# A change to a kernel

A Trainium2 kernel in raw Bass. Each change is traced through the code before it is run; then its result is given, and at the end why.

## The inputs

From the reference program:

~~~python
kernel_name = 'mk_xattn_ffn_d4_seqx_r8_8577d0'
~~~

The reference program's inputs, by name, type and shape:

~~~text
x: float32 [8, 128, 256]
ctx_2048: float32 [8, 128, 256]
mask_Bx1x2048_fk1: float32 [8, 1, 256]
mask_BxS2_ik0: int32 [8, 128]
L0_xattn_Wh: float32 [2, 128, 128]
L0_xattn_wg_w: float32 [256, 256]
L0_xattn_wo_w: float32 [256, 256]
L0_xattn_gn_gamma: float32 [256]
L0_xattn_gn_beta: float32 [256]
L0_ffn_w_fc: float32 [1024, 256]
L0_ffn_w_proj: float32 [256, 1024]
L1_xattn_Wq: float32 [128, 128]
L1_xattn_bq: float32 [128]
L1_xattn_Wk: float32 [128, 128]
L1_xattn_bk: float32 [128]
L1_xattn_Wv: float32 [128, 128]
L1_xattn_bv: float32 [128]
L1_ffn_weight: float32 [256, 256]
L1_ffn_gate_w: float32 [8, 256]
L1_ffn_A_w: float32 [8, 16, 256]
L1_ffn_B_w: float32 [8, 256, 16]
L2_xattn_Wq: float32 [256, 256]
L2_xattn_Wk: float32 [256, 256]
L2_xattn_Wv: float32 [256, 256]
L2_ffn_w_router: float32 [8, 256]
L2_ffn_wg: float32 [8, 640, 256]
L2_ffn_wu: float32 [8, 640, 256]
L2_ffn_wd: float32 [8, 256, 640]
L2_ffn_sg: float32 [2, 640, 256]
L2_ffn_su: float32 [2, 640, 256]
L2_ffn_sd: float32 [2, 256, 640]
L3_xattn_Wq: float32 [256, 256]
L3_xattn_bq: float32 [256]
L3_xattn_Wk: float32 [256, 256]
L3_xattn_bk: float32 [256]
L3_xattn_Wv: float32 [256, 256]
L3_xattn_bv: float32 [256]
L3_xattn_Wo: float32 [256, 256]
L3_xattn_bo: float32 [256]
L3_xattn_ln_gamma: float32 [256]
L3_xattn_ln_beta: float32 [256]
L3_xattn_residual_scale: float32 []
L3_ffn_gate_w: float32 [8, 256]
L3_ffn_w_gate: float32 [8, 256, 176]
L3_ffn_w_up: float32 [8, 256, 176]
L3_ffn_w_down: float32 [8, 176, 256]
L3_ffn_shgate_w: float32 [256]
L3_ffn_shw_gate: float32 [256, 352]
L3_ffn_shw_up: float32 [256, 352]
L3_ffn_shw_down: float32 [352, 256]
~~~

## The kernel

This version passes the check below. Parts that the changes do not touch are left out, as marked.

~~~python
from contextlib import ExitStack
import numpy as np
import concourse.bass as bass
from concourse import mybir
F32 = mybir.dt.float32
BF16 = mybir.dt.bfloat16
I32 = mybir.dt.int32
U32 = mybir.dt.uint32
ALU = mybir.AluOpType
ACT = mybir.ActivationFunctionType
AX = mybir.AxisListType
B, S, D = 8, 128, 256
P = 128
DC = D // P
N = B * S
HALF = N // 2
# ... lines 17 to 28 left out
L2_H, L2_HD = 32, 8
RMS_EPS = 1e-6
# ... lines 31 to 37 left out
        self.engine, self.semaphore, self.count = engine, semaphore, 0
    def mark(self, instruction):
        self.count += 1
        instruction.then_inc(self.semaphore, 1)
    def settle(self):
        self.engine.wait_ge(self.semaphore, self.count)
def over_batches(row, n=B):
    return row.unsqueeze(1).to_broadcast([row.shape[0], n, row.shape[1]])
def over_last(cols, k):
    return cols.unsqueeze(2).to_broadcast([cols.shape[0], cols.shape[1], k])
# ... lines 48 to 61 left out
def rstd_on_pool(nc, pool, T, var_ready, rstd_ready, n=1):
# ... lines 63 to 82 left out
        self.scale = self.SC[:, 8:12]
# ... lines 84 to 108 left out
def l0_attention(nc, T, sem):
# ... lines 110 to 112 left out
    step, half_set, var_ready, rstd_ready, xn_ready = map(sem, ("l0a_step", "l0a_half_set", "l0a_var", "l0a_rstd", "l0a_xn"))
    ctx_turned, xn_turned, ctxT_ready, xnT_ready = map(sem, ("l0a_ctx_turned", "l0a_xn_turned", "l0a_ctxT", "l0a_xnT"))
    k_mm, q_mm, k_ready, q_ready, v_mm, v_ready = map(sem, ("l0a_k_mm", "l0a_q_mm", "l0a_k", "l0a_q", "l0a_v_mm", "l0a_v"))
# ... lines 116 to 118 left out
    X, PS = T.X, T.PS
    F = Fp8(T)
    WV = T.view(20544, 2048)
    MAGIC = T.view(14336, 2048)
    KT = T.view(0, L0_H * N).rearrange("p (h n) -> p h n", h=L0_H)
# ... lines 124 to 130 left out
    with nc.Block() as block:
        @block.sync
        def _(sp):
            for g in range(2):
                sp.dma_start(T.CTX[:, 4 * g:4 * g + 4, :],
                             T.dram["ctx"][4 * g:4 * g + 4].rearrange("b p d -> p b d")).then_inc(ctx_in, 16)
            sp.dma_start(T.Wh[:, :, :], T.dram["Wh"].rearrange("h d e -> d h e")).then_inc(wh_in, 16)
            sp.dma_start(T.wo[:, :, :], T.dram["wo"].rearrange("(c p) n -> p c n", c=DC)).then_inc(wo_in, 16)
            sp.dma_start(T.wfc[:, :, :], T.dram["wfcT"].rearrange("(c p) n -> p c n", c=DC)).then_inc(T.wfc_in, 16)
            sp.dma_start(T.wproj[:, :, :], T.dram["wprojT"].rearrange("(c p) n -> p c n", c=L0_FC)).then_inc(T.wproj_in, 16)
            sp.dma_start(T.slot_rows.rearrange("(t p) d -> p t d", p=P),
                         T.slot_zeros.unsqueeze(1).to_broadcast([P, SLOT_TILES, D])).then_inc(slots_zeroed, 16)
            sp.wait_ge(slots_zeroed, 16)
        @block.scalar
        def _(act):
# ... lines 146 to 173 left out
            for k in range(2 * DC):
                act.wait_ge(wy_turned, k + 1)
                nc.scalar.activation(WYT[:, k // 2, (k % 2) * HALF:(k % 2 + 1) * HALF], PS[:, 4 + k, :],
                                     ACT.Copy).then_inc(wyT_ready, 1)
# ... lines 178 to 183 stand in the diff
            nc.gpsimd.tensor_copy(T.ident16[:, :], T.ident[:, :]).then_inc(half_set, 1)
            pool.wait_ge(half_set, 2)
            rstd_on_pool(nc, pool, T, var_ready, rstd_ready, 2)
# ... lines 187 to 315 left out
def l0_ffn(nc, T, sem):
    step, var_ready, rstd_ready, xn_ready = map(sem, ("l0f_step", "l0f_var", "l0f_rstd", "l0f_xn"))
# ... lines 318 to 320 left out
    inv_ready, v_ready, h8_ready, proj_mm, x_done = map(sem, ("l0f_inv", "l0f_v", "l0f_h8", "l0f_proj_mm", "l0f_x"))
    X, PS = T.X, T.PS
# ... lines 323 to 328 left out
    F = Fp8(T)
# ... lines 330 to 332 left out
        def _(pool):
            rstd_on_pool(nc, pool, T, var_ready, rstd_ready, 1)
# ... lines 335 to 409 left out
PARTS = 3
# ... lines 411 to 415 left out
POS = D
PC = POS // P
GROUPS = 4
V_PITCH = P + L1_HD
def split_rest(nc, steps, whole, first, second, third, done):
    steps.mark(nc.vector.tensor_tensor(whole, whole, first, ALU.subtract))
    steps.settle()
    steps.mark(nc.vector.tensor_copy(second, whole))
    steps.settle()
    nc.vector.tensor_tensor(third, whole, second, ALU.subtract).then_inc(done, 1)
def l1_attention(nc, T, sem):
    step, var_ready, rstd_ready, xn_ready = map(sem, ("l1a_step", "l1a_var", "l1a_rstd", "l1a_xn"))
    w_in, mask_in, mask_turned, mask_ready, const_ready = map(sem, ("l1a_w_in", "l1a_mask_in", "l1a_mask_turned", "l1a_mask", "l1a_const"))
    k_mm, q_mm, v_mm, k_copied, q_copied, v_ready = map(sem, ("l1a_k_mm", "l1a_q_mm", "l1a_v_mm", "l1a_k_copied", "l1a_q_copied", "l1a_v"))
    k_split, q_split = map(sem, ("l1a_k_split", "l1a_q_split"))
    stack_in = [sem(f"l1a_stack_in{n}") for n in range(4)]
    k_written, q_written = sem("l1a_k_written"), [sem(f"l1a_q_written{n}") for n in range(4)]
# ... lines 433 to 439 stand in the diff
    at = [0]
    def take(cols, dt=F32):
        v = T.view(at[0], cols)
        at[0] += cols
        return v if dt == F32 else v.bitcast(dt)
# ... lines 445 to 452 left out
    Q = T.XN[:, :, :].rearrange("p b t -> p (b t)")
    KP = [take(B * POS // 2, BF16) for _ in range(PARTS)]
    QP = [take(B * POS // 2, BF16) for _ in range(PARTS)]
    STACK_COLS = L1_H * POS // 2
# ... lines 457 to 465 stand in the diff
    NEGF = ring[:, 0:B * POS]
    MX = take(B * L1_H * PC).rearrange("p (b k) -> p b k", b=B)
    MT = take(2 * P).rearrange("p (r t) -> p r t", r=2)
# ... lines 469 to 475 stand in the diff
    LEAD = STEPS_B + 4
    LAG = 2
    SCALE = float(L1_HD) ** -0.5
    with nc.Block() as block:
        @block.sync
        def _(sp):
# ... lines 482 to 487 left out
            def write_parts(parts, scratch, b, written):
                for i in range(PARTS):
                    sp.dma_start(scratch[b, i].rearrange("d h t -> h d t"),
                                 parts[i][:, b * POS:(b + 1) * POS]).then_inc(written, 16)
            def load_stacks(b):
# ... lines 493 to 495 left out
                for m in range(PARTS):
                    rows = slice(PARTS * L1_HD * m, PARTS * L1_HD * (m + 1))
# ... lines 498 to 530 left out
        def _(pool):
            rstd_on_pool(nc, pool, T, var_ready, rstd_ready)
            pool.wait_ge(rstd_ready, 1)
# ... lines 534 to 541 stand in the diff
                nc.gpsimd.tensor_tensor(ATT[:, b % 2, :], ATT[:, b % 2, :], MASKB[:, b, :], ALU.mult).then_inc(att_ready, 1)
                pool.wait_ge(att_ready, b + 1)
                nc.gpsimd.tensor_tensor(X[:, b, :], X[:, b, :], ATT[:, b % 2, :], ALU.add).then_inc(x_done, 1)
            pool.wait_ge(x_done, B)
# ... lines 546 to 637 left out
        def _(dve):
# ... lines 639 to 644 left out
            for p in range(4):
                dve.wait_ge(k_copied, 2 * p + 2)
                cols = slice(p * 512, (p + 1) * 512)
                split_rest(nc, steps, K[:, cols], KP[0][:, cols], KP[1][:, cols], KP[2][:, cols], k_split)
            for p in range(4):
                dve.wait_ge(q_copied, 2 * p + 2)
                cols = slice(p * 512, (p + 1) * 512)
# ... lines 652 to 658 stand in the diff
            for n in range(B * PC):
                dve.wait_ge(v_mm, n + 1)
# ... lines 661 to 663 left out
                target = VZ[n][:, :].rearrange("p (g x) -> p g x", x=V_PITCH)[:, :, 0:P].rearrange("p g (j r) -> p g j r", r=32)[:, :, :, 0:L1_HD]
# ... lines 665 to 720 left out
    steps.mark(nc.vector.scalar_tensor_tensor(out=R.scores, in0=R.onehot[:, 0], scalar=-1e30, in1=R.scores,
                                              op0=ALU.mult, op1=ALU.add))
    steps.settle()
    first_max(nc, steps, R.scores, R.top[:, 1, :], R.onehot[:, 1], R.tie, R.priority)
def combine(nc, steps, R, out, scale, done):
# ... lines 726 to 732 left out
    nc.vector.tensor_tensor(out, R.onehot[:, 0], R.onehot[:, 1], ALU.add).then_inc(done, 1)
def softmax_weights(nc, steps, dve, R, exp_ready):
    dve.wait_ge(exp_ready, 1)
    steps.mark(nc.vector.tensor_scalar(R.weight[:, 0, :], R.gap, 1.0, None, ALU.add))
    steps.settle()
    steps.mark(nc.vector.reciprocal(R.weight[:, 0, :], R.weight[:, 0, :]))
# ... lines 739 to 744 stand in the diff
        self.onehot = take(2 * B * EXPERTS).rearrange("p (k b e) -> p k b e", k=2, b=B)
# ... lines 746 to 751 left out
    def __init__(self, T, at=0):
        self.T, self.at = T, at
    def __call__(self, cols, dt=F32):
# ... lines 755 to 758 left out
def turn_xn(nc, pe, T, xn_ready, xn_turned, bank=0):
    for c in range(DC):
        for b in range(B):
            if c == 0:
                pe.wait_ge(xn_ready, b + 1)
            t = nc.tensor.transpose(T.PS[:, bank + 2 * c + b // 4, (b % 4) * P:(b % 4 + 1) * P],
                                    T.XN[:, b, c * P:(c + 1) * P], T.ident[:, :])
            if b % 4 == 3:
                t.then_inc(xn_turned, 1)
def copy_xnT(nc, act, T, xn_turned, xnT_ready, bank=0):
    for k in range(2 * DC):
        act.wait_ge(xn_turned, k + 1)
        nc.scalar.activation(T.XNT[:, k // 2, (k % 2) * HALF:(k % 2 + 1) * HALF], T.PS[:, bank + k, :],
                             ACT.Copy).then_inc(xnT_ready, 1)
def l1_ffn(nc, T, sem):
    step, var_ready, rstd_ready, xn_ready, xn_turned, xnT_ready = map(sem, ("l1f_step", "l1f_var", "l1f_rstd", "l1f_xn", "l1f_xn_turned", "l1f_xnT"))
    w_in, low_mm, gap_ready, exp_ready, cw_ready = map(sem, ("l1f_w_in", "l1f_low_mm", "l1f_gap", "l1f_exp", "l1f_cw"))
    t_ready, t_turned, tT_ready, out_mm, x_done = map(sem, ("l1f_t", "l1f_t_turned", "l1f_tT", "l1f_out_mm", "l1f_x"))
    X, PS = T.X, T.PS
    ER = EXPERTS * RANK
    LOW = ER + EXPERTS
    take = Arena(T)
# ... lines 781 to 789 left out
    with nc.Block() as block:
        @block.sync
        def _(sp):
# ... lines 793 to 798 stand in the diff
        @block.tensor
        def _(pe):
            turn_xn(nc, pe, T, xn_ready, xn_turned)
            pe.wait_ge(w_in, 48)
            pe.wait_ge(xnT_ready, 4)
# ... lines 804 to 822 left out
        def _(act):
            copy_xnT(nc, act, T, xn_turned, xnT_ready)
            act.wait_ge(gap_ready, 1)
            nc.scalar.activation(R.gap, R.gap, ACT.Exp).then_inc(exp_ready, 1)
            for k in range(2):
                act.wait_ge(t_turned, k + 1)
                nc.scalar.activation(TWT[:, k * HALF:(k + 1) * HALF], PS[:, k, :], ACT.Copy).then_inc(tT_ready, 1)
        @block.vector
        def _(dve):
# ... lines 832 to 844 left out
            for b in range(B):
                nc.vector.tensor_tensor(TW[:, b], low(b)[:, 0:ER].rearrange("p (e r) -> p e r", e=EXPERTS),
                                        over_last(CW[:, b, :], RANK), ALU.mult).then_inc(t_ready, 1)
            for k in range(4):
                dve.wait_ge(out_mm, k + 1)
# ... lines 850 to 856 stand in the diff
            if i == 0:
                sp.wait_ge(whole_ready, side * 2 * DC + 2 * c + 2)
            elif i == 1:
                sp.wait_ge(split_done, side * 2 * DC + 2 * c + 2)
            sp.dma_start(scratch[side, :, i, c * P:(c + 1) * P, :].rearrange("b r t -> r b t"),
                         parts[i][:, c, :].rearrange("p (b t) -> p b t", b=B)).then_inc(written, 16)
def load_stacks(sp, scratch, b, k_stack, q_stack, heads, width, paired, loaded):
    k_rows, q_rows = (scratch[side, b].rearrange("i (d h) t -> i d (h t)", h=heads) for side in range(2))
    at = 0
    for i, n in enumerate(paired):
        rows = slice(at, at + n * width)
        sp.dma_start(k_stack[rows].rearrange("p h t -> p (h t)"), k_rows[0:n].rearrange("i d x -> (i d) x")).then_inc(loaded, 16)
        sp.dma_start(q_stack[rows].rearrange("p h t -> p (h t)"),
                     q_rows[i].unsqueeze(0).to_broadcast([n, width, heads * S])).then_inc(loaded, 16)
# ... lines 871 to 993 stand in the diff
                if b >= 2:
                    pe.wait_ge(x_done, b - 1)
# ... lines 996 to 1092 stand in the diff
                if b >= 2:
                    dve.wait_ge(att_turned, b - 1)
                steps.mark(nc.vector.reciprocal(REC[:, r, :], PS[:, 4 + r, D:2 * D]))
                steps.settle()
                nc.vector.tensor_tensor(ATT[:, r, :], PS[:, 4 + r, 0:D], REC[:, r, :], ALU.mult).then_inc(att_ready, 1)
            def add(b):
# ... lines 1099 to 1108 left out
        self.n_shared, self.cols, self.sigmoid_router = n_shared, cols, sigmoid_router
        self.before, self.slots_after = before, slots_after
# ... lines 1111 to 1116 left out
    step, var_ready, rstd_ready, xn_ready, xn_turned, xnT_ready = map(s, ("step", "var", "rstd", "xn", "xn_turned", "xnT"))
# ... lines 1118 to 1121 left out
    rows_in, written = [s("rows_in0"), s("rows_in1")], [s("written0"), s("written1")]
# ... lines 1123 to 1125 left out
    X, PS = T.X, T.PS
    chunks, starts, cols, pieces, before = shape.chunks, shape.starts, shape.cols, shape.pieces, shape.before
# ... lines 1128 to 1132 left out
    take = Arena(T)
# ... lines 1134 to 1158 left out
    ROWS = lower[:, 0:2 * D].rearrange("p (r d) -> p r d", r=2)
# ... lines 1160 to 1482 left out
def l3_attention(nc, T, sem):
    step, var_ready, rstd_ready, xn_ready, xn_turned, xnT_ready = map(sem, ("l3a_step", "l3a_var", "l3a_rstd", "l3a_xn", "l3a_xn_turned", "l3a_xnT"))
    w_in, small_in, proj_mm, copied, v_mm, v_ready, split_done = map(sem, ("l3a_w_in", "l3a_small_in", "l3a_proj_mm", "l3a_copied", "l3a_v_mm", "l3a_v", "l3a_split"))
    written = [sem("l3a_k_written"), sem("l3a_q_written")]
    BUFS = 2
    stack_in = [sem(f"l3a_stack_in{n}") for n in range(BUFS)]
    score_mm, clip_ready, exp_ready, pv_mm, att_ready, out_mm, delta_ready, x_done = map(sem, ("l3a_score_mm", "l3a_clip", "l3a_exp", "l3a_pv_mm", "l3a_att", "l3a_out_mm", "l3a_delta", "l3a_x"))
    wk_in, beta_added, stacks_zeroed, padded_zeroed, first_ready = map(sem, ("l3a_wk_in", "l3a_beta", "l3a_stacks_zeroed", "l3a_padded_zeroed", "l3a_first"))
    X, PS = T.X, T.PS
    HH = L3_H // 2
    PITCH = P + L3_HD
    ROWS = sum(L3_PAIRED) * L3_HD
    NG = 2
    SCALE = float(L3_HD) ** -0.5
    LIM = SCORE_LIM / SCALE
    take = Arena(T)
    WQ, WK, WV, WO = (take(DC * D).rearrange("p (c o) -> p c o", c=DC) for _ in range(4))
# ... lines 1500 to 1504 left out
    parts = [[take(DC * N // 2, BF16).rearrange("p (c n) -> p c n", c=DC) for _ in range(PARTS)] for _ in range(2)]
    whole = [take(DC * N).rearrange("p (c n) -> p c n", c=DC) for _ in range(2)]
    stacks = take(2 * BUFS * L3_H * S // 2)
    every = stacks.bitcast(BF16).rearrange("p (s h t) -> p s h t", h=L3_H, t=S)
    STK = [[every[:, side * BUFS + n] for n in range(BUFS)] for side in range(2)]
    padded = take((2 * B + 1) * NG * PITCH)
    VZ = [padded[:, n * NG * PITCH:(n + 1) * NG * PITCH] for n in range(2 * B)]
    OZ = padded[:, 2 * B * NG * PITCH:]
    VT = take(2 * D).rearrange("p (r o) -> p r o", r=2)
    CLIP = take(2 * 8 * S).rearrange("p (s h n) -> p s h n", s=2, h=8)
    SLOTS = 4
    E = take(SLOTS * 8 * S).rearrange("p (s h n) -> p s h n", s=SLOTS, h=8)
    REC = take(2 * D).rearrange("p (r d) -> p r d", r=2)
    CT = take(DC * N).rearrange("p (c n) -> p c n", c=DC)
    DELTA = take(B * D).rearrange("p (b d) -> p b d", b=B)
    LAG = 2
    UNITS = 2
    with nc.Block() as block:
# ... lines 1523 to 1621 left out
            def copies(side):
                for k in range(4):
                    act.wait_ge(proj_mm, 4 * side + k + 1)
                    cols = slice((k % 2) * HALF, (k % 2 + 1) * HALF)
                    for target, done in ((parts[side][0], first_ready), (whole[side], copied)):
                        nc.scalar.activation(target[:, k // 2, cols], PS[:, 4 + k, :], ACT.Identity,
                                             bias=BQK[:, 1 - side, k // 2:k // 2 + 1]).then_inc(done, 1)
# ... lines 1629 to 1638 left out
        def _(dve):
# ... lines 1640 to 1651 left out
            def split(side):
                for k in range(4):
                    dve.wait_ge(copied, 4 * side + k + 1)
                    cols = slice((k % 2) * HALF, (k % 2 + 1) * HALF)
                    split_rest(nc, steps, whole[side][:, k // 2, cols], *(parts[side][i][:, k // 2, cols] for i in range(PARTS)), split_done)
# ... lines 1657 to 1707 left out
            for b in range(B):
                nc.vector.scalar_tensor_tensor(out=X[:, b, :], in0=DELTA[:, b, :], scalar=T.rstd[:, b:b + 1],
                                               in1=X[:, b, :], op0=ALU.mult, op1=ALU.add).then_inc(x_done, 1)
# ... lines 1711 to 1717 stand in the diff
    T.slot_results = T.scratch("slot_results", [SLOT_TILES * P, D], F32)
def more_arrays(a, out):
# ... lines 1720 to 1725 left out
    out["l1f_low"] = np.concatenate([a["L1_ffn_A_w"].reshape(EXPERTS * RANK, D).T, a["L1_ffn_gate_w"].T], axis=1)
    out["l1f_b"] = a["L1_ffn_B_w"].transpose(0, 2, 1).reshape(EXPERTS * RANK, D)
# ... lines 1728 to 1733 stand in the diff
    out["l2f_router"] = a["L2_ffn_w_router"].T
    by_row = np.arange(D).reshape(L3_H, L3_HD).T.reshape(D)
# ... lines 1736 to 1749 left out
    out["full_tiles"] = np.tile(P * np.arange(B, dtype=np.float32), EXPERTS)
    out["tile_numbers"] = np.repeat(np.arange(SLOT_TILES, dtype=np.float32), EXPERTS - 1)
SUBLAYERS = [l0_attention, l0_ffn, l1_attention, l1_ffn, l2_attention, l2_ffn, l3_attention, l3_ffn]
# ... lines 1753 to 1758 stand in the diff
    with ExitStack() as ctx:
        def sb(name, shape, dt=F32):
            return ctx.enter_context(nc.sbuf_tensor(name, shape, dt))
        def sem(name):
            return ctx.enter_context(nc.semaphore(name))
        T.X = sb("X", [P, B, D])
        T.XN = sb("XN", [P, B, D])
        T.XNT = sb("XNT", [P, DC, N])
        T.CTX = sb("CTX", [P, B, D])
        T.CTXT = sb("CTXT", [P, DC, N])
        T.ident = sb("ident", [P, P])
        T.ident16 = sb("ident16", [P, P], BF16)
        T.ones = sb("ones", [P, P])
        T.priority = sb("priority", [P, EXPERTS])
        T.bn = sb("bn", [P, B, 6])
        T.mv = sb("mv", [P, B, 2])
        T.vareps = sb("vareps", [P, B])
        T.rstd = sb("rstd", [P, B])
        T.minus_half = sb("minus_half", [P, 2 * P])
        arena = sb("arena", [P, ARENA])
        T.view = lambda at, n: arena[:, at:at + n]
        at = 24576
        T.Wh, T.DnT, T.wg, T.wo, T.gn, T.wfc, T.wproj = (
            T.view(at + a, n * k).rearrange("p (n k) -> p n k", n=n)
# ... lines 1783 to 1788 stand in the diff
        T.scratch = lambda name, shape, dt: nc.dram_tensor(name, shape, dt, kind="Internal").ap()
# ... lines 1790 to 1793 left out
            def _(sp):
                sp.dma_start(T.priority[:, :], T.dram["priority"].unsqueeze(0).to_broadcast([P, EXPERTS])).then_inc(priority_in, 16)
                sp.wait_ge(priority_in, 16)
            @block.vector
            def _(dve):
                nc.vector.memset(T.ones[:, :], 1.0).then_inc(consts_set, 1)
                nc.vector.memset(T.slot_zeros, 0.0).then_inc(consts_set, 1)
                dve.wait_ge(consts_set, 2)
# ... lines 1802 to 1811 left out
            def _(sp):
                for b in range(0, B, 2):
                    sp.dma_start(out[b:b + 2].rearrange("b p d -> p b d"), T.X[:, b:b + 2, :]).then_inc(stored, 16)
                sp.wait_ge(stored, 16 * (B // 2))
# ... lines 1816 to 1837 left out
    dram = {k: nc.dram_tensor("in_" + k, v.shape, mybir.dt.from_np(v.dtype), kind="ExternalInput").ap()
            for k, v in arrays.items()}
# ... lines 1840 to 1843 left out
~~~

## The check

Each version is built for the chip and then run in the instruction-level simulator with its race detector on. The run must end, and the outputs must be finite and agree with the reference within bounds. A version can fail by a data race, a semaphore race, a deadlock, NaN or inf, wrong values, a read of memory that it has not written, or a refusal by the build. The simulator fills memory that was never written with NaN and refuses most reads of bytes that still belong to an earlier tile.

## Change 1, to the kernel above

~~~diff
--- before.py
+++ after.py
@@ -178,6 +178,7 @@
         @block.gpsimd
         def _(pool):
             nc.gpsimd.memset(T.minus_half[:, :], -0.5).then_inc(half_set, 1)
+            nc.gpsimd.memset(T.padded, 0.0).then_inc(T.padded_zeroed, 1)
             pool.wait_ge(half_set, 1)
             pool.wait_ge(ident_in, 16)
             rstd_on_pool(nc, pool, T, var_ready, rstd_ready, 1)
@@ -433,7 +434,7 @@
     maxrow_in = [sem("l1a_maxrow_in0"), sem("l1a_maxrow_in1")]
     probe_mm, probe_read, maxT_ready = map(sem, ("l1a_probe_mm", "l1a_probe_read", "l1a_maxT"))
     score_mm, exp_ready, pv_mm, att_ready, x_done = map(sem, ("l1a_score_mm", "l1a_exp", "l1a_pv_mm", "l1a_att", "l1a_x"))
-    padded_zeroed, const_copied = sem("l1a_padded_zeroed"), sem("l1a_const_copied")
+    const_copied = sem("l1a_const_copied")
     den_read, maskb_in = sem("l1a_den_read"), sem("l1a_maskb_in")
     X, PS = T.X, T.PS
     BUFS = 4
@@ -457,9 +458,7 @@
     stacks = take(2 * BUFS * STACK_COLS)
     every = stacks.bitcast(BF16).rearrange("p (s h t) -> p s h t", h=L1_H, t=POS)
     KS, QS = ([every[:, side * BUFS + n] for n in range(BUFS)] for side in range(2))
-    padded = take((B * PC + 1) * GROUPS * V_PITCH)
-    VZ = [padded[:, n * GROUPS * V_PITCH:(n + 1) * GROUPS * V_PITCH] for n in range(B * PC)]
-    OZ = padded[:, B * PC * GROUPS * V_PITCH:]
+    VZ, OZ = T.padded_tiles[:B * PC], T.padded_tiles[B * PC]
     VT = take(2 * P).rearrange("p (r o) -> p r o", r=2)
     ring = take(4 * GROUPS * POS)
     E = ring.rearrange("p (s j t) -> p s j t", s=4, j=GROUPS)
@@ -469,7 +468,7 @@
     MTP = take(2 * PARTS * P // 2, BF16).rearrange("p (r i t) -> p r i t", r=2, i=PARTS)
     REC = take(2 * POS).rearrange("p (r t) -> p r t", r=2)
     ATT = take(2 * POS).rearrange("p (r t) -> p r t", r=2)
-    assert at[0] <= ARENA, at[0]
+    assert at[0] <= PADDED_AT, at[0]
     STEPS_B = GROUPS * PC
     MK = L1_H * PC
     RING = L1_H + 1
@@ -534,8 +533,6 @@
             nc.gpsimd.memset(stacks[64:BIAS_ROW, 0:STACK_COLS], 0.0).then_inc(const_ready, 1)
             nc.gpsimd.memset(stacks[BIAS_ROW:P, 0:STACK_COLS], TWO_BF16_ONES).then_inc(const_ready, 1)
             pool.wait_ge(const_ready, 2)
-            nc.gpsimd.memset(padded[:, :], 0.0).then_inc(padded_zeroed, 1)
-            pool.wait_ge(padded_zeroed, 1)
             pool.wait_ge(maskb_in, 16)
             for b in range(B):
                 pool.wait_ge(den_read, 2 * b + 2)
@@ -652,7 +649,7 @@
                 split_rest(nc, steps, Q[:, cols], QP[0][:, cols], QP[1][:, cols], QP[2][:, cols], q_split)
             nc.vector.tensor_scalar(NEGROW[0:1, :], NEGF[0:1, :], 1.0, NEG / SCALE, ALU.subtract, ALU.mult).then_inc(mask_ready, 1)
             dve.wait_ge(mask_ready, 2)
-            dve.wait_ge(padded_zeroed, 1)
+            dve.wait_ge(T.padded_zeroed, 1)
             ones_at = OZ[:, :].rearrange("p (g x) -> p g x", x=V_PITCH)[:, :, 0:P].rearrange("p g (j r) -> p g j r", r=32)
             for g in range(GROUPS):
                 steps.mark(nc.vector.memset(ones_at[:, g, :, 0:L1_HD], 1.0))
@@ -739,6 +736,8 @@
     steps.settle()
     steps.mark(nc.vector.tensor_tensor(R.weight[:, 1, :], R.gap, R.weight[:, 0, :], ALU.mult))
     steps.settle()
+def value_blocks(tile, width):
+    return tile.rearrange("p (g x) -> p g x", x=P + width)[:, :, 0:P].rearrange("p g (j r) -> p g j r", r=32)[:, :, :, 0:width]
 class Routing:
     def __init__(self, take, priority):
         self.scores = take(B * EXPERTS).rearrange("p (b e) -> p b e", b=B)
@@ -793,6 +792,9 @@
             sp.dma_start(LOWT[:, :, :], T.dram["l1f_low"].rearrange("(c p) o -> p c o", c=DC)).then_inc(w_in, 16)
             sp.dma_start(WT[:, :, :], T.dram["l1f_w"].rearrange("(c p) o -> p c o", c=DC)).then_inc(w_in, 16)
             sp.dma_start(BT[:, :], T.dram["l1f_b"]).then_inc(w_in, 16)
+            sp.dma_start(T.l2_wkv, T.dram["l2_wkv"].rearrange("(c p) o -> p c o", c=DC)).then_inc(T.l2_w_in, 16)
+            sp.dma_start(T.l2_wq, T.dram["l2_wq"].rearrange("(c p) o -> p c o", c=DC)).then_inc(T.l2_w_in, 16)
+            sp.dma_start(T.l2_heads, T.dram["l2_heads"]).then_inc(T.l2_w_in, 16)
         @block.gpsimd
         def _(pool):
             rstd_on_pool(nc, pool, T, var_ready, rstd_ready)
@@ -850,7 +852,6 @@
                 nc.vector.tensor_tensor(X[:, 2 * k:2 * k + 2, :], X[:, 2 * k:2 * k + 2, :],
                                         PS[:, 4 + k, :].rearrange("p (b d) -> p b d", b=2), ALU.add).then_inc(x_done, 1)
             dve.wait_ge(x_done, 4)
-L2_PAIRED = (3, 3, 3)
 def write_parts(sp, scratch, side, parts, whole_ready, split_done, written):
     for i in range(PARTS):
         for c in range(DC):
@@ -871,123 +872,120 @@
         at += n * width
 def l2_attention(nc, T, sem):
     step, var_ready, rstd_ready, xn_ready, xn_turned, xnT_ready = map(sem, ("l2a_step", "l2a_var", "l2a_rstd", "l2a_xn", "l2a_xn_turned", "l2a_xnT"))
-    w_in, proj_mm, squared, v_ready, proj_read = map(sem, ("l2a_w_in", "l2a_proj_mm", "l2a_squared", "l2a_v", "l2a_proj_read"))
-    v_mm = sem("l2a_v_mm")
-    wq_in, log_ready, stacks_zeroed, padded_zeroed = map(sem, ("l2a_wq_in", "l2a_log", "l2a_stacks_zeroed", "l2a_padded_zeroed"))
-    ms_ready, rms_ready, qk_ready, qk_turned, whole_ready, split_done = map(sem, ("l2a_ms", "l2a_rms", "l2a_qk", "l2a_turned", "l2a_whole", "l2a_split"))
-    written = [sem("l2a_k_written"), sem("l2a_q_written")]
-    BUFS = 4
-    stack_in = [sem(f"l2a_stack_in{n}") for n in range(BUFS)]
+    k_mm, q_mm, v_mm, k_copied, k_squared, q_squared = map(sem, ("l2a_k_mm", "l2a_q_mm", "l2a_v_mm", "l2a_k_copied", "l2a_k_squared", "l2a_q_squared"))
+    sums, ms_ready, log_ready, root_ready = map(sem, ("l2a_sums", "l2a_ms", "l2a_log", "l2a_root"))
+    krms_ready, k_ready, q_ready, k_turned, q_turned, kT_ready = map(sem, ("l2a_krms", "l2a_k", "l2a_q", "l2a_k_turned", "l2a_q_turned", "l2a_kT"))
+    qz_act, qz_dve, v_ready = map(sem, ("l2a_qz_act", "l2a_qz_dve", "l2a_v"))
     score_mm, exp_ready, pv_mm, att_ready, att_turned, x_done = map(sem, ("l2a_score_mm", "l2a_exp", "l2a_pv_mm", "l2a_att", "l2a_att_turned", "l2a_x"))
     X, PS = T.X, T.PS
-    SLOTS = 4
-    HH = L2_H // 2
-    PITCH = P + L2_HD
-    ROWS = PARTS * PARTS * L2_HD
+    NG = 4
+    SLOTS = 2
+    UNITS = DC
+    SCALE = float(L2_HD) ** -0.5
+    WQ, WKV, HEADS = T.l2_wq, T.l2_wkv, T.l2_heads
     take = Arena(T)
-    WQ = take(DC * D).rearrange("p (c o) -> p c o", c=DC)
-    WKV = take(DC * 2 * D).rearrange("p (c o) -> p c o", c=DC)
-    KQ = take(2 * B * D)
-    KN, QN = (KQ[:, n * B * D:(n + 1) * B * D].rearrange("p (b d) -> p b d", b=B) for n in range(2))
-    SQ = take(2 * D).rearrange("p (r d) -> p r d", r=2)
+    KRAW = take(B * D).rearrange("p (b d) -> p b d", b=B)
+    KN = take(B * D).rearrange("p (b d) -> p b d", b=B)
+    QN = take(B * D).rearrange("p (b d) -> p b d", b=B)
+    SQ = take(2 * B * D).rearrange("p (k b d) -> p k b d", k=2, b=B)
     MS = take(2 * B * L2_H).rearrange("p (k b h) -> p k b h", k=2, b=B)
     RMS = take(2 * B * L2_H).rearrange("p (k b h) -> p k b h", k=2, b=B)
-    parts = [[take(DC * N // 2, BF16).rearrange("p (c n) -> p c n", c=DC) for _ in range(PARTS)] for _ in range(2)]
-    whole = take(DC * N).rearrange("p (c n) -> p c n", c=DC)
-    stacks = take(2 * BUFS * L2_H * S // 2)
-    every = stacks.bitcast(BF16).rearrange("p (s h t) -> p s h t", h=L2_H, t=S)
-    KS, QS = ([every[:, side * BUFS + n] for n in range(BUFS)] for side in range(2))
-    padded = take((2 * B + 1) * 4 * PITCH)
-    VZ = [padded[:, n * 4 * PITCH:(n + 1) * 4 * PITCH] for n in range(2 * B)]
-    OZ = padded[:, 2 * B * 4 * PITCH:]
-    E = KQ.rearrange("p (s h n) -> p s h n", s=SLOTS, h=8)
+    NEWTON = take(B * L2_H).rearrange("p (b h) -> p b h", b=B)
+    KT = take(DC * N).rearrange("p (c n) -> p c n", c=DC)
+    QZ = take(DC * NG * N).rearrange("p (c b g t) -> p c b g t", c=DC, b=B, g=NG)
+    E = take(SLOTS * NG * 512).rearrange("p (s j g n) -> p s j g n", s=SLOTS, j=4, g=NG)
     REC = take(2 * D).rearrange("p (r d) -> p r d", r=2)
-    NEWTON = REC[:, 0, :].rearrange("p (b h) -> p b h", b=B)
     ATT = take(2 * D).rearrange("p (r d) -> p r d", r=2)
-    LAG = 2
-    UNITS = 4
-    SCALE = float(L2_HD) ** -0.5
+    assert take.at <= T.l2_at
+    VZ, OZ = T.padded_tiles[:2 * B], T.padded_tiles[2 * B]
+    def halves(h):
+        return slice(4 * h, 4 * h + 4)
     with nc.Block() as block:
-        @block.sync
-        def _(sp):
-            sp.dma_start(WKV[:, :, :], T.dram["l2_wkv"].rearrange("(c p) o -> p c o", c=DC)).then_inc(w_in, 16)
-            sp.dma_start(WQ[:, :, :], T.dram["l2_wq"].rearrange("(c p) o -> p c o", c=DC)).then_inc(wq_in, 16)
-            for side in range(2):
-                write_parts(sp, T.scr_l2, side, parts[side], whole_ready, split_done, written[side])
-            for side in range(2):
-                sp.wait_ge(written[side], 16 * DC * PARTS)
-            sp.wait_ge(stacks_zeroed, 1)
-            for b in range(B):
-                if b >= BUFS:
-                    sp.wait_ge(score_mm, UNITS * (b - BUFS + 1))
-                load_stacks(sp, T.scr_l2, b, KS[b % BUFS], QS[b % BUFS], L2_H, L2_HD, L2_PAIRED, stack_in[b % BUFS])
         @block.gpsimd
         def _(pool):
             rstd_on_pool(nc, pool, T, var_ready, rstd_ready)
-            pool.wait_ge(rstd_ready, 1)
-            nc.gpsimd.memset(padded[:, :], 0.0).then_inc(padded_zeroed, 1)
-            pool.wait_ge(padded_zeroed, 1)
-            nc.gpsimd.memset(stacks[64:P], 0.0).then_inc(stacks_zeroed, 1)
+            for b in range(B):
+                if b % 4 == 0:
+                    pool.wait_ge(krms_ready, b // 4 + 1)
+                    pool.wait_ge(k_copied, 2 * (b // 4) + 2)
+                nc.gpsimd.tensor_tensor(KN[:, b, :].rearrange("p (h d) -> p h d", h=L2_H), KRAW[:, b, :].rearrange("p (h d) -> p h d", h=L2_H),
+                                        over_last(RMS[:, 0, b, :], L2_HD), ALU.mult).then_inc(k_ready, 1)
         @block.tensor
         def _(pe):
-            pe.wait_ge(w_in, 16)
+            pe.wait_ge(T.l2_w_in, 48)
             for b in range(B):
                 for c in range(DC):
                     t = nc.tensor.matmul(PS[:, b // 2, (b % 2) * D:(b % 2 + 1) * D], T.CTXT[:, c, b * S:(b + 1) * S], WKV[:, c, 0:D],
                                          start=(c == 0), stop=(c == DC - 1))
                 if b % 2:
-                    t.then_inc(proj_mm, 1)
-            turn_xn(nc, pe, T, xn_ready, xn_turned, bank=4)
-            pe.wait_ge(xnT_ready, 4)
-            pe.wait_ge(wq_in, 16)
-            for b in range(B):
-                for c in range(DC):
-                    t = nc.tensor.matmul(PS[:, 4 + b // 2, (b % 2) * D:(b % 2 + 1) * D], T.XNT[:, c, b * S:(b + 1) * S], WQ[:, c, :],
-                                         start=(c == 0), stop=(c == DC - 1))
-                if b % 2:
-                    t.then_inc(proj_mm, 1)
-            for side, rows in ((0, KN), (1, QN)):
-                pe.wait_ge(qk_ready, B * (side + 1))
-                for c in range(DC):
-                    for b in range(B):
-                        t = nc.tensor.transpose(PS[:, 4 * side + 2 * c + b // 4, (b % 4) * P:(b % 4 + 1) * P],
-                                                rows[:, b, c * P:(c + 1) * P], T.ident[:, :])
-                        if b % 4 == 3:
-                            t.then_inc(qk_turned, 1)
-            pe.wait_ge(whole_ready, 4)
-            for b in range(B):
-                for c in range(DC):
-                    t = nc.tensor.matmul(PS[:, b // 2, (b % 2) * D:(b % 2 + 1) * D], T.CTXT[:, c, b * S:(b + 1) * S], WKV[:, c, D:2 * D],
-                                         start=(c == 0), stop=(c == DC - 1))
-                if b % 2:
-                    t.then_inc(v_mm, 1)
+                    t.then_inc(k_mm, 1)
+            for h in range(2):
+                for c in range(DC):
+                    for i in range(4):
+                        if c == 0:
+                            pe.wait_ge(xn_ready, 4 * h + i + 1)
+                        t = nc.tensor.transpose(PS[:, 4 + 2 * h + c, i * P:(i + 1) * P], T.XN[:, 4 * h + i, c * P:(c + 1) * P], T.ident[:, :])
+                    t.then_inc(xn_turned, 1)
+            for h in range(2):
+                pe.wait_ge(xnT_ready, 2 * h + 2)
+                for b in range(4 * h, 4 * h + 4):
+                    for c in range(DC):
+                        t = nc.tensor.matmul(PS[:, 4 + b // 2, (b % 2) * D:(b % 2 + 1) * D], T.XNT[:, c, b * S:(b + 1) * S], WQ[:, c, :],
+                                             start=(c == 0), stop=(c == DC - 1))
+                    if b % 2:
+                        t.then_inc(q_mm, 1)
+            def values(p):
+                if p == 0:
+                    pe.wait_ge(kT_ready, 2 * DC)
+                for b in (2 * p, 2 * p + 1):
+                    for c in range(DC):
+                        t = nc.tensor.matmul(PS[:, p, (b % 2) * D:(b % 2 + 1) * D], T.CTXT[:, c, b * S:(b + 1) * S], WKV[:, c, D:2 * D],
+                                             start=(c == 0), stop=(c == DC - 1))
+                t.then_inc(v_mm, 1)
+            def turn_heads(rows, bank, h, turned):
+                for c in range(DC):
+                    for i in range(4):
+                        t = nc.tensor.transpose(PS[:, bank + 2 * h + c, i * P:(i + 1) * P], rows[:, 4 * h + i, c * P:(c + 1) * P], T.ident[:, :])
+                    t.then_inc(turned, 1)
+            for h in range(2):
+                pe.wait_ge(k_ready, 4 * h + 4)
+                pe.wait_ge(k_squared, 4 * h + 4)
+                turn_heads(KN, 0, h, k_turned)
+            values(0)
+            values(1)
+            pe.wait_ge(q_ready, 4)
+            turn_heads(QN, 4, 0, q_turned)
+            values(2)
+            values(3)
+            pe.wait_ge(q_ready, 8)
+            turn_heads(QN, 4, 1, q_turned)
             pe.wait_ge(v_ready, DC * B)
-            pe.wait_ge(whole_ready, 8)
             def scores(n):
-                b, u = n // UNITS, n % UNITS
-                c, g0 = u // 2, 2 * (u % 2)
-                if u == 0:
-                    pe.wait_ge(stack_in[b % BUFS], 16 * 2 * PARTS * (b // BUFS + 1))
-                if n >= 2:
-                    pe.wait_ge(exp_ready, n - 1)
-                for k in range(8):
-                    h = HH * c + 4 * (k % 4) + g0 + k // 4
-                    t = nc.tensor.matmul(PS[:, 2 * (n % 2) + k // 4, (k % 4) * S:(k % 4 + 1) * S],
-                                         KS[b % BUFS][:, h, :], QS[b % BUFS][:, h, :], start=True, stop=True)
+                b, c = n // UNITS, n % UNITS
+                if b % 4 == 0:
+                    pe.wait_ge(qz_act, 4 * (b // 4) + 2 * c + 2)
+                    pe.wait_ge(qz_dve, 4 * (b // 4) + 2 * c + 2)
+                if n:
+                    pe.wait_ge(exp_ready, n)
+                for j in range(4):
+                    rows = slice(32 * j, 32 * j + 32)
+                    t = nc.tensor.matmul(PS[:, j, :], KT[rows, c, b * S:(b + 1) * S], QZ[rows, c, b].rearrange("p g t -> p (g t)"),
+                                         start=True, stop=True)
                 t.then_inc(score_mm, 1)
             def weigh(n):
-                b, u = n // UNITS, n % UNITS
-                c, g0 = u // 2, 2 * (u % 2)
+                b, c = n // UNITS, n % UNITS
                 pe.wait_ge(exp_ready, n + 1)
-                if u == 0 and b >= 2:
+                if n == 0:
+                    pe.wait_ge(qz_act, 8)
+                    pe.wait_ge(qz_dve, 8)
+                if c == 0 and b >= 2:
                     pe.wait_ge(att_ready, b - 1)
                 for half, tile in ((0, VZ[2 * b + c]), (1, OZ)):
-                    for k in range(8):
-                        g, j = g0 + k // 4, k % 4
-                        t = nc.tensor.matmul(PS[32 * j:32 * j + 32, 4 + b % 2, half * D + c * S:half * D + (c + 1) * S],
-                                             tile[:, g * P + 32 * j:g * P + 32 * j + 32], E[:, n % SLOTS, k, :],
-                                             start=(g == 0 and half == 0),
-                                             stop=(g == 3 and half == 1))
+                    for g in range(NG):
+                        for j in range(4):
+                            t = nc.tensor.matmul(PS[32 * j:32 * j + 32, 4 + b % 2, half * D + c * S:half * D + (c + 1) * S],
+                                                 tile[:, g * P + 32 * j:g * P + 32 * j + 32], E[:, n % SLOTS, j, g, :],
+                                                 start=(g == 0 and half == 0), stop=(g == NG - 1 and half == 1))
                 t.then_inc(pv_mm, 1)
             def turn_back(b):
                 pe.wait_ge(att_ready, b + 1)
@@ -996,97 +994,112 @@
                 for c in range(DC):
                     t = nc.tensor.transpose(PS[:, 6 + b % 2, c * P:(c + 1) * P], ATT[:, b % 2, c * S:(c + 1) * S], T.ident[:, :])
                 t.then_inc(att_turned, 1)
-            for n in range(B * UNITS + LAG):
-                if n < B * UNITS:
-                    scores(n)
-                if n >= LAG:
-                    weigh(n - LAG)
+            for n in range(B * UNITS):
+                scores(n)
+                if n:
+                    weigh(n - 1)
                 if n >= 2 * UNITS and n % UNITS == 0:
                     turn_back(n // UNITS - 2)
+            weigh(B * UNITS - 1)
+            turn_back(B - 2)
             turn_back(B - 1)
         @block.scalar
         def _(act):
-            def inverse_root(side):
-                act.wait_ge(ms_ready, side + 1)
-                nc.scalar.activation(RMS[:, side], MS[:, side], ACT.Ln).then_inc(log_ready, 1)
-                act.wait_ge(log_ready, side + 1)
-                nc.scalar.activation(RMS[:, side], RMS[:, side], ACT.Exp, scale=-0.5).then_inc(rms_ready, 1)
-            def squares(side):
-                for b in range(B):
-                    act.wait_ge(proj_mm, 4 * side + b // 2 + 1)
-                    if side or b >= 2:
-                        act.wait_ge(proj_read, B * side + b - 1)
-                    nc.scalar.activation(SQ[:, b % 2, :], PS[:, 4 * side + b // 2, (b % 2) * D:(b % 2 + 1) * D],
-                                         ACT.Square).then_inc(squared, 1)
-            def copies(side):
-                for k in range(4):
-                    act.wait_ge(qk_turned, 4 * side + k + 1)
-                    if side:
-                        act.wait_ge(split_done, k + 1)
-                    cols = slice((k % 2) * HALF, (k % 2 + 1) * HALF)
-                    nc.scalar.activation(parts[side][0][:, k // 2, cols], PS[:, 4 * side + k, :], ACT.Copy)
-                    nc.scalar.activation(whole[:, k // 2, cols], PS[:, 4 * side + k, :], ACT.Copy).then_inc(whole_ready, 1)
-            squares(0)
-            copy_xnT(nc, act, T, xn_turned, xnT_ready, bank=4)
-            inverse_root(0)
-            squares(1)
-            inverse_root(1)
-            copies(0)
-            copies(1)
+            nc.scalar.preload_act_table_set("natural_log_exp_and_others")
+            def inverse_root(side, part, n):
+                act.wait_ge(ms_ready, n + 1)
+                nc.scalar.activation(RMS[:, side, part], MS[:, side, part], ACT.Ln).then_inc(log_ready, 1)
+                act.wait_ge(log_ready, n + 1)
+                nc.scalar.activation(RMS[:, side, part], RMS[:, side, part], ACT.Exp, scale=-0.5).then_inc(root_ready, 1)
+            def masked(h, c, g, done):
+                nc.scalar.activation(QZ[:, c, halves(h), g, :], PS[:, 4 + 2 * h + c, :].rearrange("p (b t) -> p b t", b=4), ACT.Copy,
+                                     scale=HEADS[:, g:g + 1]).then_inc(done, 1)
+            for p in range(4):
+                act.wait_ge(k_mm, p + 1)
+                nc.scalar.activation(KRAW[:, 2 * p:2 * p + 2, :], PS[:, p, :].rearrange("p (b d) -> p b d", b=2), ACT.Copy).then_inc(k_copied, 1)
+                for b in (2 * p, 2 * p + 1):
+                    nc.scalar.activation(SQ[:, 0, b, :], PS[:, p, (b % 2) * D:(b % 2 + 1) * D], ACT.Square).then_inc(k_squared, 1)
+            for k in range(2 * DC):
+                act.wait_ge(xn_turned, k + 1)
+                nc.scalar.activation(T.XNT[:, k % 2, (k // 2) * HALF:(k // 2 + 1) * HALF], PS[:, 4 + k, :], ACT.Copy).then_inc(xnT_ready, 1)
+            inverse_root(0, halves(0), 0)
+            inverse_root(0, halves(1), 1)
+            for b in range(B):
+                act.wait_ge(q_mm, b // 2 + 1)
+                nc.scalar.activation(SQ[:, 1, b, :], PS[:, 4 + b // 2, (b % 2) * D:(b % 2 + 1) * D], ACT.Square).then_inc(q_squared, 1)
+            inverse_root(1, halves(0), 2)
+            for h in range(2):
+                for c in range(DC):
+                    act.wait_ge(k_turned, 2 * h + c + 1)
+                    nc.scalar.activation(KT[:, c, h * HALF:(h + 1) * HALF], PS[:, 2 * h + c, :], ACT.Copy).then_inc(kT_ready, 1)
+            inverse_root(1, halves(1), 3)
+            for h in range(2):
+                for c in range(DC):
+                    act.wait_ge(q_turned, 2 * h + c + 1)
+                    for g in (0, 1):
+                        masked(h, c, g, qz_act)
             for n in range(B * UNITS):
                 act.wait_ge(score_mm, n + 1)
                 if n >= SLOTS:
                     act.wait_ge(pv_mm, n - SLOTS + 1)
-                nc.scalar.activation(E[:, n % SLOTS].rearrange("p (a h) n -> p a (h n)", a=2), PS[:, 2 * (n % 2):2 * (n % 2) + 2, :],
-                                     ACT.Exp, scale=SCALE).then_inc(exp_ready, 1)
+                nc.scalar.activation(E[:, n % SLOTS].rearrange("p j g n -> p j (g n)"), PS[:, 0:4, :], ACT.Exp, scale=SCALE).then_inc(exp_ready, 1)
         @block.vector
         def _(dve):
             steps = Steps(dve, step)
-            ones_at = OZ[:, :].rearrange("p (g x) -> p g x", x=PITCH)[:, :, 0:P].rearrange("p g (j r) -> p g j r", r=32)
-            def mean_squares(side):
-                for b in range(B):
-                    dve.wait_ge(squared, B * side + b + 1)
-                    nc.vector.tensor_reduce(MS[:, side, b, :], SQ[:, b % 2, :].rearrange("p (h d) -> p h d", h=L2_H),
-                                            AX.X, ALU.add).then_inc(proj_read, 1)
-                dve.wait_ge(proj_read, B * (side + 1))
-                nc.vector.tensor_scalar(MS[:, side], MS[:, side], 1.0 / L2_HD, RMS_EPS, ALU.mult, ALU.add).then_inc(ms_ready, 1)
-            def unit_heads(side, target):
-                dve.wait_ge(rms_ready, side + 1)
-                steps.mark(nc.vector.tensor_tensor(NEWTON, RMS[:, side], RMS[:, side], ALU.mult))
-                steps.settle()
-                steps.mark(nc.vector.tensor_tensor(NEWTON, NEWTON, MS[:, side], ALU.mult))
-                steps.settle()
-                steps.mark(nc.vector.tensor_scalar(NEWTON, NEWTON, -0.5, 1.5, ALU.mult, ALU.add))
-                steps.settle()
-                steps.mark(nc.vector.tensor_tensor(RMS[:, side], RMS[:, side], NEWTON, ALU.mult))
-                steps.settle()
-                for b in range(B):
-                    nc.vector.tensor_tensor(target[:, b, :].rearrange("p (d h) -> p h d", h=L2_H),
-                                            PS[:, 4 * side + b // 2, (b % 2) * D:(b % 2 + 1) * D].rearrange("p (h d) -> p h d", h=L2_H),
-                                            over_last(RMS[:, side, b, :], L2_HD), ALU.mult).then_inc(qk_ready, 1)
-            def split(side):
-                for k in range(4):
-                    dve.wait_ge(whole_ready, 4 * side + k + 1)
-                    cols = slice((k % 2) * HALF, (k % 2 + 1) * HALF)
-                    split_rest(nc, steps, whole[:, k // 2, cols], *(parts[side][i][:, k // 2, cols] for i in range(PARTS)), split_done)
+            def mean_squares(side, h, squared):
+                for b in range(4 * h, 4 * h + 4):
+                    dve.wait_ge(squared, b + 1)
+                    nc.vector.tensor_reduce(MS[:, side, b, :], SQ[:, side, b, :].rearrange("p (h d) -> p h d", h=L2_H),
+                                            AX.X, ALU.add).then_inc(sums, 1)
+                dve.wait_ge(sums, B * side + 4 * h + 4)
+                nc.vector.tensor_scalar(MS[:, side, halves(h)], MS[:, side, halves(h)], 1.0 / L2_HD, RMS_EPS, ALU.mult, ALU.add).then_inc(ms_ready, 1)
+            def newton(side, h):
+                dve.wait_ge(root_ready, 2 * side + h + 1)
+                rms, ms, fix = RMS[:, side, halves(h)], MS[:, side, halves(h)], NEWTON[:, halves(h)]
+                steps.mark(nc.vector.tensor_tensor(fix, rms, rms, ALU.mult))
+                steps.settle()
+                steps.mark(nc.vector.tensor_tensor(fix, fix, ms, ALU.mult))
+                steps.settle()
+                steps.mark(nc.vector.tensor_scalar(fix, fix, -0.5, 1.5, ALU.mult, ALU.add))
+                steps.settle()
+                return nc.vector.tensor_tensor(rms, rms, fix, ALU.mult)
+            def unit_queries(h):
+                for b in range(4 * h, 4 * h + 4):
+                    nc.vector.tensor_tensor(QN[:, b, :].rearrange("p (h d) -> p h d", h=L2_H),
+                                            PS[:, 4 + b // 2, (b % 2) * D:(b % 2 + 1) * D].rearrange("p (h d) -> p h d", h=L2_H),
+                                            over_last(RMS[:, 1, b, :], L2_HD), ALU.mult).then_inc(q_ready, 1)
             row_stats(nc, steps, T, lambda b: X[:, b, :], LN_EPS, var_ready)
-            mean_squares(0)
             dve.wait_ge(rstd_ready, 1)
             normalise(nc, T, lambda b: X[:, b, :], lambda b: T.XN[:, b, :], xn_ready)
-            unit_heads(0, KN)
-            mean_squares(1)
-            unit_heads(1, QN)
-            split(0)
-            split(1)
-            dve.wait_ge(padded_zeroed, 1)
-            for g in range(4):
-                steps.mark(nc.vector.memset(ones_at[:, g, :, 0:L2_HD], 1.0))
-            for b in range(B):
-                dve.wait_ge(v_mm, b // 2 + 1)
-                for c in range(DC):
-                    target = VZ[2 * b + c][:, :].rearrange("p (g x) -> p g x", x=PITCH)[:, :, 0:P].rearrange("p g (j r) -> p g j r", r=32)[:, :, :, 0:L2_HD]
-                    nc.vector.tensor_copy(target, PS[:, b // 2, (b % 2) * D + c * P:(b % 2) * D + (c + 1) * P]
-                                          .rearrange("p (j g d) -> p g j d", j=4, g=4)).then_inc(v_ready, 1)
+            mean_squares(0, 0, k_squared)
+            mean_squares(0, 1, k_squared)
+            newton(0, 0).then_inc(krms_ready, 1)
+            newton(0, 1).then_inc(krms_ready, 1)
+            mean_squares(1, 0, q_squared)
+            mean_squares(1, 1, q_squared)
+            for h in range(2):
+                steps.mark(newton(1, h))
+                steps.settle()
+                unit_queries(h)
+            def value_tiles(p):
+                dve.wait_ge(v_mm, p + 1)
+                for b in (2 * p, 2 * p + 1):
+                    for c in range(DC):
+                        nc.vector.tensor_copy(value_blocks(VZ[2 * b + c], L2_HD),
+                                              PS[:, p, (b % 2) * D + c * P:(b % 2) * D + (c + 1) * P]
+                                              .rearrange("p (j g d) -> p g j d", j=4, g=NG)).then_inc(v_ready, 1)
+            def masked(h):
+                for c in range(DC):
+                    dve.wait_ge(q_turned, 2 * h + c + 1)
+                    for g in (2, 3):
+                        nc.vector.tensor_scalar(QZ[:, c, halves(h), g, :], PS[:, 4 + 2 * h + c, :].rearrange("p (b t) -> p b t", b=4),
+                                                HEADS[:, g:g + 1], None, ALU.mult).then_inc(qz_dve, 1)
+            value_tiles(0)
+            value_tiles(1)
+            masked(0)
+            value_tiles(2)
+            value_tiles(3)
+            masked(1)
             def attended(b):
                 dve.wait_ge(pv_mm, UNITS * (b + 1))
                 r = b % 2
@@ -1711,7 +1724,6 @@
             dve.wait_ge(x_done, B)
 def more_tensors(T, sb, sem):
     T.scr_k = T.scratch("scr_k", [B, PARTS, L1_HD, L1_H, POS], BF16)
-    T.scr_l2 = T.scratch("scr_l2", [2, B, PARTS, D, S], BF16)
     T.scr_l3 = T.scratch("scr_l3", [2, B, PARTS, D, S], BF16)
     T.scr_q = T.scratch("scr_q", [B, PARTS, L1_HD, L1_H, POS], BF16)
     T.slot_rows = T.scratch("slot_rows", [SLOT_TILES * P, D], F32)
@@ -1728,6 +1740,7 @@
     kv = np.concatenate([a["L2_xattn_Wk"], a["L2_xattn_Wv"]], axis=0).T
     out["l2_wkv"] = np.concatenate([kv[:, 0::2], kv[:, 1::2]], axis=1)
     out["l2_wq"] = a["L2_xattn_Wq"].T
+    out["l2_heads"] = np.tile(np.repeat(np.eye(4, dtype=np.float32), L2_HD, axis=0), (4, 1))
     out["l2f_gate_up"] = np.concatenate([np.concatenate([a["L2_ffn_wg"], a["L2_ffn_sg"]]).transpose(0, 2, 1),
                                          np.concatenate([a["L2_ffn_wu"], a["L2_ffn_su"]]).transpose(0, 2, 1)], axis=2)
     out["l2f_down"] = np.concatenate([a["L2_ffn_wd"], a["L2_ffn_sd"]]).transpose(0, 2, 1)
@@ -1753,6 +1766,8 @@
 class Tensors:
     pass
 ARENA = 42160
+PADDED_AT = ARENA - D - 16 - (2 * B + 1) * 4 * (P + L2_HD)
+L2_W_AT = PADDED_AT - 3 * DC * D - 4
 def build(nc, dram, out):
     T = Tensors()
     T.dram = dram
@@ -1783,6 +1798,14 @@
             for a, n, k in ((0, L0_H, L0_HD), (256, L0_H, S), (512, DC, D), (1024, DC, D), (1536, 2, D),
                             (2048, DC, L0_F), (4096, L0_FC, D)))
         T.slot_zeros = T.view(ARENA - D, D)
+        T.padded = T.view(PADDED_AT, (2 * B + 1) * 4 * (P + L2_HD))
+        T.padded_tiles = [T.padded[:, n * 4 * (P + L2_HD):(n + 1) * 4 * (P + L2_HD)] for n in range(2 * B + 1)]
+        T.padded_zeroed = sem("padded_zeroed")
+        T.l2_at = L2_W_AT
+        T.l2_wkv = T.view(L2_W_AT, 2 * DC * D).rearrange("p (c o) -> p c o", c=DC)
+        T.l2_wq = T.view(L2_W_AT + 2 * DC * D, DC * D).rearrange("p (c o) -> p c o", c=DC)
+        T.l2_heads = T.view(L2_W_AT + 3 * DC * D, 4)
+        T.l2_w_in = sem("l2_w_in")
         T.wfc_in = sem("wfc_in")
         T.wproj_in = sem("wproj_in")
         T.PS = ctx.enter_context(nc.psum_tensor("PS", [P, BANKS, 512], F32))
~~~

### Trace

1. The diff, in order.
- L0 attention, Pool: memset of `T.padded`, increment of `T.padded_zeroed`.
- L1 attention: its own `padded` and semaphore go; `VZ`, `OZ` come from `T.padded_tiles`; the assert uses `PADDED_AT`; the Pool memset goes; DVE waits on the shared semaphore.
- `value_blocks` is added.
- L1 ffn, SP: three weight DMAs on `T.l2_w_in`.
- `L2_PAIRED`, `scr_l2` and the SP program of L2 go.
- L2 attention is rewritten: `KRAW`, `KN`, `QN`, `SQ`, `KT`, `QZ`, `E`, banks 0-7, new semaphores.
- `l2_heads`, `PADDED_AT`, `L2_W_AT` and the views are added.

2. Addresses, in 4-byte columns. The shared tiles take 17*4*136 = 9248. `PADDED_AT` = 42160-256-16-9248 = 32640, ending at 41888, below `slot_zeros` at 41904. `L2_W_AT` = 31100; 1536 weight columns and 4 head columns end at 32640. The L0 weights start at 24576; the `wfc` slot of 2048 gives L0_F = 1024, so `wproj` is 2048 long from 28672 and ends at 30720. Other L0 views are left out.

3. Does L1 attention fit below 32640? The printed takes are 6144 (parts), 16384 (stacks), 256, 4096, 256, 256, 384, 512 and 512, or 28800, with 16 heads of width 8. That leaves 3840 columns for the takes left out, which the old assert held to 4112. The total cannot be formed; no printed line exceeds the limit.

4. Does L2 fit? 3*2048 + 4096 + 512 + 512 + 256 + 2048 + 8192 + 4096 + 512 + 512 = 26880, below `T.l2_at` = 31100. It fits.

5. Who writes the padded tiles? Pool zeroes them in L0. DVE in L1 waits on `T.padded_zeroed`, writes ones into `OZ` and values into `VZ`; PE reads after those. L2 never zeroes again. L1 uses pitch 136, 4 groups, four blocks of 8 at spacing 32; `value_blocks` with width 8 names the same columns. L2's copies replace L1's values, and the ones remain valid. The weight DMAs stop at 32640. L1 ffn's own takes are partly left out.

6. Are the weights ready? Three DMAs give 48 and PE waits for 48. ACT and DVE read `HEADS` only after `q_turned`, which PE raises later. They are ordered.

7. K path. PE fills banks 0-3. ACT waits `k_mm` p+1, copies and squares. DVE sums after `k_squared`, and ACT's Ln/Exp wait `ms_ready` 1 and 2. Pool waits `krms_ready` 1 and `k_copied` 2 for b=0, then 2 and 4 for b=4; all its operands are SBUF. PE turns half 0 into banks 0,1 after `k_squared` 4, when ACT has read them; half 1 needs 8. `values(0)` waits `kT_ready` 4 before reusing bank 0. Closed.

8. Q path. `XN` turns fill banks 4,5 then 6,7, and ACT's k maps to c = k%2, half k//2, matching. Q matmuls of half h wait `xnT_ready` 2 or 4. DVE reads Q only after `mean_squares(1, 1)`, hence after `q_squared` 8, so ACT is off those banks. PE turns half 0 after `q_ready` 4, half 1 after 8.

9. Is `NEWTON` reused without order? `newton(0, 0)`'s last op reads half 0 and `newton(1, 0)` overwrites it. Between them DVE waits for later ops of its own (`steps.settle`, `sums`). The kernel already lets a later increment cover an earlier op: L3's `split` reads `parts[side][0]` after only `copied`. Closed.

10. Can the startup chain deadlock? ACT order: K squares, XNT copies, roots 0 and 1, Q squares, root 2, KT copies, root 3. Roots 2 and 3 need `ms_ready` 3 and 4, both issued by DVE before it waits `root_ready` 3. KT copies need `k_turned`, fed by Pool from `krms_ready` 2, already raised. `newton(1, 1)` waits `root_ready` 4, needing only those. No cycle.

11. The masked queries. `l2_heads` is one where (p%32)//8 == g. ACT writes g=0,1 and DVE g=2,3, disjoint parts of `QZ`. Both read bank 4+2h+c after the same `q_turned`, and nothing orders the two reads. The Trainium skill's PSUM page says a ScalarE read with a VectorE read of one bank and quadrant raises a collision on the chip. They are two reads of unchanging data, so there is no data hazard; whether the check counts read with read is not shown. may come later through its value copies, but no wait guarantees that. This stays an open risk.

12. Scores. Row tile j reads partitions 32j to 32j+31 and writes bank j alone, 512 columns: different row tiles use different banks. Waits for b=0 are 2 then 4 on both `qz` semaphores; for b=4, 6 then 8. `v_ready` 16 frees banks 0-3. The column (g,t) of bank j is head 16c+4j+g, the order `E` holds.

13. Weigh. The window g*128+32j sees the block at 136g+32j, offset 8g, giving row 32j+8g+d. Start clears quadrant j; half 1 has untouched columns with clear bits and overwrites. At c=1 the c=0 sums are finished. `weigh(0)` waits for both `qz` semaphores at 8 before writing bank 4.

14. Loop, n=0,1,2. `scores(1)` waits `exp_ready` 1. Exp 2 waits `pv_mm` 1, from `weigh(0)`, issued at n=1 before `scores(2)`. At n=15, exp waits `pv_mm` 14, from `weigh(13)`, issued at n=14. The tail issues `weigh(15)`, then turns back 6 and 7; the loop's last was 5 at n=14. `attended(7)` waits `att_turned` 6, met by that one. The call order of `add` is left out, but its turns keep the old sequence.

15. Legality. `scale=HEADS[:, g:g+1]` is a [128,1] fp32 operand, which the ScalarE page allows. The Trainium skill does not say how `preload_act_table_set` is built. Semaphores fall slightly in number, and no printed reader of `scr_l2` remains.

16. Forecast: layout, counts and bank handovers hold. The riskiest new access is the paired ACT and DVE read of banks 4-7, closed as data by `q_turned` before it and `qz_act`/`qz_dve` 8 after it, and open only as a read-read bank conflict. The unseen L1 takes are the second risk. A pass is the likelier result.

Verdict before the run: it passes the check (chance of passing: 70 in 100).

### Result

The version failed with a data race.

~~~text
PsumBankConflict: PSUM bank conflict (core 0): Activation READ(PS) and the earlier DVE READ(PS) both use PSUM bank 4, partitions 0-31, and nothing orders them: the earlier instruction is DVE instruction #621 and engine Activation is only synchronized with DVE instructions through #603.
Prior Instruction I-4550 : DVE TensorScalarPtr out=[dt.float32@arena_set+13952:[[42160, 128], [512, 4], [1, 128]]] in=[dt.float32@PS_set+2048:[[4096, 128], [1, 512]], dt.float32@arena_set+32639:[[42160, 128], [1, 1]]] op0=AluOpType.mult reverse0=False op1=AluOpType.bypass reverse1=False apply_transpose=False is_tensor_scalar_addr=False is_scalar_tensor_tensor=False is_tensor_tensor_scan=False negate_second_output=False  update:S[l2a_qz_dve]++1
Current Instruction I-4369 : ACT Activation wait:S[l2a_q_turned]>=1 out=[dt.float32@arena_set+13568:[[42160, 128], [512, 4], [1, 128]]] in=[dt.float32@PS_set+2048:[[4096, 128], [1, 512]], 0, dt.float32@arena_set+32636:[[42160, 128], [1, 1]], 0] func=ActivationFunctionType.Copy  update:S[l2a_qz_act]++1
~~~

## Trying a fix

Step 11 found this fault as its open risk. Here h=0, c=0: Activation's g=0 read (`HEADS` column 32636) and DVE's g=3 read (32639) share bank 4, both behind `l2a_q_turned`. A repair can put one engine's reads of each bank before the other's.

~~~diff
--- before.py
+++ after.py
@@ -1091,5 +1091,5 @@
             def masked(h):
                 for c in range(DC):
-                    dve.wait_ge(q_turned, 2 * h + c + 1)
+                    dve.wait_ge(qz_act, 4 * h + 2 * c + 2)
                     for g in (2, 3):
                         nc.vector.tensor_scalar(QZ[:, c, halves(h), g, :], PS[:, 4 + 2 * h + c, :].rearrange("p (b t) -> p b t", b=4),
~~~

`qz_act` reaches 2, 4, 6 and 8 as ACT finishes its two reads of banks 4 to 7, so each DVE read follows them, and through ACT's wait also the PE turn. ACT's masking needs only `q_turned` and `ms_ready` 4, neither behind DVE's masking, so no cycle appears. `weigh(0)` already waits for both counts at 8. The remaining risk is a later fault in the new loop or in the unseen lines of `add`. Chance of passing: 88 in 100.

The patched version passed the check.

The run confirms that the conflict is gone and no second fault shows in the check; the patched version was not run on a chip. DVE's wait cures the fault. It gives up the overlap of both engines within one bank, not across banks. ACT could instead wait on `qz_dve`, with DVE's wait put back to `q_turned`; that form was not run.

In the forecast, "needs only `q_turned` and `ms_ready` 4" is false: in program order ACT also waits on `k_mm`, `xn_turned`, `log_ready`, `q_mm` and `k_turned`. None of these lies behind DVE's masking either, so the conclusion that no cycle appears holds.

## Why change 1 failed

The deciding rule is in the Trainium skill's PSUM page and in the message: two engines may not access one bank and quadrant at once, reads included. Disjoint `QZ` outputs do not separate the bank accesses. By that page, a chip where the two reads overlap raises `PSUM_COLLISION` and mostly returns wrong data to the readers. This kernel on a chip is not run.

Before the change, ACT's `copies` alone read the turned banks; DVE's `split` worked on `whole` in SBUF.

The trace in hindsight. The verdict before the run was wrong. Step 11 found the exact pair and stated that "nothing orders the two reads". It then played the fault down with "They are two reads of unchanging data, so there is no data hazard".

That took the pair to be no threat to the values, although the step kept it as an open risk. The PSUM page, in the passage the step relied on, says colliding readers mostly get wrong data. The check's list names a data race, and the result counts this read-read bank conflict as one.

Step 16 repeats the mistake, calling the reads "closed as data". The waits it cites guard PE's writes before and after; they do not order the two readers.

Step 9 closed on the kernel's existing habit and an L3 analogy. Its better ground is that DVE is a strict FIFO and waits for its own later `sums` before `newton(1, 0)`.

The column totals in steps 2 to 4 recount correctly, and 13568 in the message agrees with the L2 takes before `QZ`.

To carry over. When a change splits evacuation of one PSUM bank between ScalarE and VectorE, treat the two reads as a conflict unless a semaphore orders them or they touch different banks or quadrants. Disjoint outputs and unchanging data do not help.
